# A change to a kernel

A Trainium2 kernel in Tile. Each change is traced through the code before it is run; then its result is given, and at the end why.

## The inputs

From the reference program:

~~~python
kernel_name = 'mk_cond_seq_d4_seqx_r4_7ec04a'
~~~

The reference program's inputs, by name, type and shape:

~~~text
x: float32 [4, 512, 256]
condB_gatescore: float32 [4]
itok_B_0_15: int32 [4]
itok_B_0_7: int32 [4]
itok_B_34_63: int32 [4]
fside_Bx16xSxS_0: float32 [4, 16, 512, 512]
mask_Bx1xSxS_bk0: bool [4, 1, 512, 512]
L0_cond_Wq: float32 [256, 256]
L0_cond_bq: float32 [256]
L0_cond_Wk: float32 [256, 256]
L0_cond_bk: float32 [256]
L0_cond_Wv: float32 [256, 256]
L0_cond_bv: float32 [256]
L0_cond_Wo: float32 [256, 256]
L0_cond_bo: float32 [256]
L0_cond_W1: float32 [256, 1024]
L0_cond_b1: float32 [1024]
L0_cond_W2: float32 [1024, 256]
L0_cond_b2: float32 [256]
L0_cond_gamma1: float32 [256]
L0_cond_beta1: float32 [256]
L0_cond_gamma2: float32 [256]
L0_cond_beta2: float32 [256]
L1_cond_down_W: float32 [64, 256]
L1_cond_down_b: float32 [64]
L1_cond_up_W: float32 [256, 64]
L1_cond_up_b: float32 [256]
L1_cond_expert_W: float32 [16, 64, 64]
L1_cond_expert_b: float32 [16, 64]
L1_cond_domain_emb: float32 [16, 64]
L1_cond_ln_gamma: float32 [256]
L1_cond_ln_beta: float32 [256]
L2_cond_Wi: float32 [8, 256, 1024]
L2_cond_bi: float32 [8, 1024]
L2_cond_Wo: float32 [8, 1024, 256]
L2_cond_bo: float32 [8, 256]
L2_cond_gamma: float32 [8, 256]
L2_cond_beta: float32 [8, 256]
L3_cond_W_ada: float32 [256, 512]
L3_cond_b_ada: float32 [512]
L3_cond_Wq: float32 [256, 256]
L3_cond_bq: float32 [256]
L3_cond_Wk: float32 [256, 256]
L3_cond_bk: float32 [256]
L3_cond_Wv: float32 [256, 256]
L3_cond_bv: float32 [256]
L3_cond_Wo: float32 [256, 256]
L3_cond_bo: float32 [256]
L3_cond_W1: float32 [256, 1024]
L3_cond_b1: float32 [1024]
L3_cond_W2: float32 [1024, 256]
L3_cond_b2: float32 [256]
L3_cond_g2: float32 [256]
L3_cond_beta2: float32 [256]
~~~

## The kernel

This version passes the check below. Parts that the changes do not touch are left out, as marked.

~~~python
import math
from contextlib import ExitStack
import numpy as np
import concourse.bass as bass
import concourse.tile as tile
from concourse import mybir
from concourse.masks import make_identity
from concourse._compat import with_exitstack
F32 = mybir.dt.float32
F32R = mybir.dt.float32r
BF16 = mybir.dt.bfloat16
I32 = mybir.dt.int32
U8 = mybir.dt.uint8
# ... lines 14 to 16 left out
B, T, D, H, DH, FF = 4, 512, 256, 16, 16, 1024
P = 128
NT = T // P
KT = D // P
FC = FF // P
# ... lines 22 to 28 stand in the diff
    nc = tc.nc
    sb = ctx.enter_context(tc.tile_pool(name="sb", bufs=1))
    psp = ctx.enter_context(tc.tile_pool(name="psp", bufs=1, space=bass.MemoryType.PSUM))
    drp = ctx.enter_context(tc.tile_pool(name="drp", bufs=1, space=bass.MemoryType.DRAM))
    cnt = [0]
    MARKS.clear()
    def mark(l):
        MARKS.append((nc.get_next_instruction_name(), l))
    def uid(s):
        cnt[0] += 1
        return f"{s}_{cnt[0]}"
    def st(shape, dt, tag, bufs=1):
        return sb.tile(shape, dt, tag=tag, name=uid(tag), bufs=bufs)
    def pt(shape, tag, bufs):
        return psp.tile(shape, F32, tag=tag, name=uid(tag), bufs=bufs)
    def mm_bank():
        return pt([P, 512], "mm", 2)
    ident = st([P, P], F32, "ident")
# ... lines 47 to 52 stand in the diff
    nc.gpsimd.memset(mhalf, -0.5)
    cmask = st([P, T], BF16, "cmask")
    nc.gpsimd.memset(cmask, 0.0)
    nc.gpsimd.affine_select(
        cmask[:, T - P :], cmask[:, T - P :], [[-1, P]], ALU.is_ge, NEG, base=0, channel_multiplier=1
# ... lines 58 to 62 left out
    def row_bcast(src, n, tag, bufs=1):
# ... lines 64 to 66 left out
    def split(hi, lo, src):
        nc.vector.tensor_copy(hi, src)
        nc.vector.tensor_tensor(lo, src, hi.bitcast(F32), ALU.subtract)
    def dh(ap):
        return ap.rearrange("p (h d) -> p d h", d=DH)
    def mm3(o, l, r, start, stop):
        nc.tensor.matmul(o, l[0], r[0], start=start, stop=False)
        nc.tensor.matmul(o, l[0], r[1], start=False, stop=False)
        nc.tensor.matmul(o, l[1], r[0], start=False, stop=stop)
# ... lines 76 to 82 stand in the diff
            hook(rv)
        if gamma is not None:
            for kk in range(k):
                nc.vector.tensor_scalar(
                    rv[:, kk], rv[:, kk], gamma[:, kk : kk + 1], 1.0 if scale is None else scale, ALU.mult, ALU.mult
                )
        elif scale is not None:
            nc.vector.tensor_scalar(rv, rv, scale, None, ALU.mult)
        hi = st([P, k, n], F32R, tag + "h")
        lo = st([P, k, n], F32R, tag + "l")
# ... lines 93 to 111 left out
        ps = mm_bank()
# ... lines 113 to 117 left out
    def fold_row(rv, k, beta, bias_b, tag):
        ps = mm_bank()
        for kk in range(k):
            nc.tensor.matmul(
                ps[:, :D], beta[:, kk : kk + 1].to_broadcast([P, P]), rv[:, kk, :], start=kk == 0, stop=kk == k - 1
            )
        o = st([P, D], F32, tag)
        nc.vector.tensor_tensor(o, ps[:, :D], bias_b, ALU.add)
        return o
    def spill(b):
        xs = drp.tile([T, D], F32, tag="xs", name=uid("xs"), bufs=4)
# ... lines 129 to 135 stand in the diff
        s6 = st([P, NT, 6], F32, "s6", 2)
        mv = st([P, NT, 2], F32, "mv", 3)
        for i in range(NT):
            nc.vector.bn_stats(s6[:, i], x[:, i])
            nc.vector.bn_aggr(mv[:, i], s6[:, i])
        ve = st([P, NT], F32, "ve", 2)
        nc.vector.tensor_scalar(ve, mv[:, :, 1], eps, None, ALU.add)
# ... lines 143 to 151 stand in the diff
    def ln_affine(h, x, eps, gam, bet):
        mv, rs = ln_stats(x, eps)
# ... lines 154 to 160 stand in the diff
            ps = mm_bank()
            for i in range(NT):
# ... lines 163 to 169 stand in the diff
        nc.gpsimd.memset(v, 0.0)
# ... lines 171 to 177 stand in the diff
            for f in range(KT):
                ps = mm_bank()
                for k in range(KT):
                    mm3(ps, sl(w, slice(None), k, slice(f * P, (f + 1) * P)), sl(hT, slice(None), k), k == 0, k == KT - 1)
                hml = st([P, 3, T], BF16, "qk", 2)
                r1 = st([P, T], F32, "g", 2)
                nc.scalar.activation(hml[:, 0], ps, AF.Identity, bias=bcol[:, f : f + 1])
                nc.vector.scalar_tensor_tensor(r1, ps, bcol[:, f : f + 1], hml[:, 0], ALU.add, ALU.subtract)
# ... lines 186 to 191 stand in the diff
        for i in range(NT):
            ps = mm_bank()
# ... lines 194 to 278 stand in the diff
            if hh % 2 == 1:
# ... lines 280 to 366 stand in the diff
        for x, k in enumerate(k_list):
# ... lines 368 to 378 stand in the diff
                for i in range(2):
                    o = acc[:, i]
                    ts_ = slice(i * P, (i + 1) * P)
                    beg, end = c == 0 and i == 0, c == FC - 1
# ... lines 383 to 425 stand in the diff
            def hook(rv):
                r["b"] = fold_cols(rv, beta, I[f"{pre}_b{c}"], f"A_fb{c}", sc or 1.0, c != "v")
            Wd[c] = load_w(w2d(I[f"{pre}_W{c}"], KT), KT, D, f"A_W{c}", gamma, sc, hook, c != "v")
            Wd["b" + c] = r["b"]
        bvf = r["b"]
        def hooko(rv):
            r["o"] = fold_row(rv, KT, bvf, bo, "A_fbo")
        Wd["o"] = load_w(w2d(I[f"{pre}_Wo"], KT), KT, D, "A_Wo", None, None, hooko)
        Wd["bo"] = r["o"]
# ... lines 435 to 441 stand in the diff
                hook(rv, n)
# ... lines 443 to 451 stand in the diff
                nc.vector.tensor_scalar(r2, r2, scale2, None, ALU.mult)
            w2.append((st([P, FC // 2, D], F32R, "F2h", 2), st([P, FC // 2, D], F32R, "F2l", 2)))
# ... lines 454 to 460 stand in the diff
            for f in range(4):
                for kk in range(KT):
                    nc.tensor.matmul(
                        ps[:, f : f + 1], rv[:, kk, f * P : (f + 1) * P], beta[:, kk : kk + 1],
                        start=kk == 0, stop=kk == KT - 1,
                    )
            nc.vector.tensor_tensor(b1[:, 4 * n : 4 * n + 4], ps[:, :4], b1[:, 4 * n : 4 * n + 4], ALU.add)
        Wd["w1"], Wd["w2"] = load_ffn(
            w2d(I[f"{pre}_W1"], KT), w2d(I[f"{pre}_W2"], FC), gamma, hook, 0.5 if sig else None
        )
        if sig:
            b17 = st([P, FC], F32, "F_b17")
            nc.vector.tensor_scalar(b17, b1, 0.851, None, ALU.mult)
            Wd["b1"] = (b1, b17)
# ... lines 475 to 521 stand in the diff
        for k in range(KT):
            nc.tensor.transpose(ps[:, k * A : (k + 1) * A], dw[:, k * P : (k + 1) * P], ident[:A, :A])
        dwt = st([P, KT, A], F32, "g", 2)
# ... lines 525 to 531 stand in the diff
        for k in range(KT):
            nc.tensor.transpose(ps[:A, k * P : (k + 1) * P], uw[:, k], ident)
        uwt = st([A, D], F32, "g", 2)
        nc.scalar.copy(uwt, ps[:A, :D])
        W1["up"] = (st([A, D], F32R, "uwh"), st([A, D], F32R, "uwl"))
        split(*W1["up"], uwt)
# ... lines 538 to 557 left out
        for b in range(B):
# ... lines 559 to 566 left out
            we = st([A, A], F32, "we", 1)
            nc.vector.tensor_scalar(we, ident[:A, :A], inv[:, b : b + 1], None, ALU.mult)
            nc.vector.scalar_tensor_tensor(we, ps[:A, :A], val[:, b : b + 1], we, ALU.mult, ALU.add)
            pair = (st([A, A], F32R, f"weh{b}"), st([A, A], F32R, f"wel{b}"))
            split(*pair, we)
            bb = st([A, 1], F32, f"ebb{b}")
# ... lines 573 to 582 stand in the diff
        g = st([P, T], F32, "g", 2)
# ... lines 584 to 590 stand in the diff
        gh2 = st([P, T], F32R, "gh", 2)
# ... lines 592 to 614 stand in the diff
            I["L2_cond_Wi"][dsl].rearrange("e (k p) n -> p (e k) n", p=P),
            I["L2_cond_Wo"][dsl].rearrange("e (k p) n -> p (e k) n", p=P),
            None,
        )
        b1 = st([P, FC], F32, "E_b1", 2)
        nc.sync.dma_start(b1, I["L2_cond_bi"][dsl].rearrange("e (n p) -> p (e n)", p=P))
# ... lines 621 to 639 stand in the diff
        ids = st([P, B], I32, "ids3")
        nc.sync.dma_start(ids, I["itok_B_34_63"].partition_broadcast(P))
        tf = st([P, B], F32, "tf")
        nc.vector.tensor_copy(tf, ids)
        q0 = st([P, B], F32, "q0")
        qh = st([P, B], BF16, "q0h")
# ... lines 646 to 657 left out
        nf = st([P, B], F32, "nf")
# ... lines 659 to 662 left out
        for n in range(2):
# ... lines 664 to 674 left out
            nc.vector.tensor_tensor(y, y, nf, ALU.add)
            nc.vector.tensor_scalar(y, y, 3.14159, -3.14159, ALU.min, ALU.max)
            nc.scalar.activation(s[:, n], y, AF.Sin)
        th = st([P, 2, B], F32, "th3")
        nc.scalar.activation(th, s, AF.Tanh, scale=0.5)
        nc.vector.tensor_scalar(th, th, 0.5, 0.5, ALU.mult, ALU.add)
# ... lines 681 to 687 stand in the diff
        nc.sync.dma_start(bb, I["L3_cond_b_ada"].partition_broadcast(P))
        ps = mm_bank()
        for k in range(KT):
            nc.tensor.matmul(ps, W3["emb"][:, k, b : b + 1].to_broadcast([P, P]), wa[:, k], start=k == 0, stop=k == KT - 1)
        ss = st([P, 2, D], F32, "z", 1)
        nc.vector.tensor_tensor(ss.rearrange("p n d -> p (n d)"), ps, bb, ALU.add)
# ... lines 694 to 770 stand in the diff
                               "gamma1", "beta1", "gamma2", "beta2")],
    *[f"L1_cond_{n}" for n in ("down_W", "down_b", "up_W", "up_b", "expert_W", "expert_b", "domain_emb",
                               "ln_gamma", "ln_beta")],
    *[f"L2_cond_{n}" for n in ("Wi", "bi", "Wo", "bo", "gamma", "beta")],
    *[f"L3_cond_{n}" for n in ("W_ada", "b_ada", "Wq", "bq", "Wk", "bk", "Wv", "bv", "Wo", "bo", "W1", "b1",
                               "W2", "b2", "g2", "beta2")],
]
def kernel(**inputs):
# ... lines 779 to 781 left out
    half = D // 2
    arrays = {n: np.ascontiguousarray(inputs[n]) for n in _INS}
    arrays["mask_Bx1xSxS_bk0"] = arrays["mask_Bx1xSxS_bk0"].view(np.int32)
    arrays["freqs"] = np.exp(
        np.arange(half, dtype=np.float32) * np.float32(-math.log(10000.0) / (half - 1))
    ).astype(np.float32)
    I = {}
    feed = {}
    for n, a in arrays.items():
# ... lines 791 to 797 stand in the diff
~~~

## The check

Each version is built for the chip and then run in the instruction-level simulator with its race detector on. The run must end, and the outputs must be finite and agree with the reference within bounds. A version can fail by a data race, a semaphore race, a deadlock, NaN or inf, wrong values, a read of memory that it has not written, or a refusal by the build. The simulator fills memory that was never written with NaN and refuses most reads of bytes that still belong to an earlier tile. Tile gives a tile its slot at its first write; tiles of one tag take their slots in the order in which the code first writes them, while other ready work may be reordered; a deadlock over slots is found when the kernel is built.

## Change 1, to the kernel above

~~~diff
--- before.py
+++ after.py
@@ -22,7 +22,8 @@
 A = 64
 NEG = -1.0e30
 LOOK, LAG = 3, 2
-AHEAD = 0
+CLAG = 22
+BURST = 4
 MARKS = []
 @with_exitstack
 def kernel_body(ctx, tc, I, out):
@@ -47,6 +48,8 @@
     make_identity(nc, ident)
     negid = st([P, P], BF16, "negid")
     nc.scalar.mul(negid, ident, NEG)
+    identb = st([P, P], BF16, "identb")
+    nc.vector.tensor_copy(identb, ident)
     one1 = st([1, 1], F32, "one1")
     nc.gpsimd.memset(one1, 1.0)
     mhalf = st([P, NT], F32, "mhalf")
@@ -76,7 +79,7 @@
     def sl(pair, *idx):
         return tuple(t[idx] for t in pair)
     def load_w(src, k, n, tag, gamma=None, scale=None, hook=None, perm=False):
-        raw = st([P, 1024], F32, "wst", 2)
+        raw = st([P, 1024], F32, "wst", 1)
         rv = raw[:, : k * n].rearrange("p (k n) -> p k n", n=n)
         nc.sync.dma_start(rv, src)
         if hook is not None:
@@ -129,7 +132,7 @@
         nc.sync.dma_start(xs.rearrange("(i p) d -> p i d", p=P), X[b])
         X[b] = xs
     def fetch(b):
-        x = st([P, NT, D], F32, "X", 3)
+        x = st([P, NT, D], F32, "X", 2)
         nc.sync.dma_start(x, X[b].rearrange("(i p) d -> p i d", p=P))
         X[b] = x
     def ln_stats(x, eps):
@@ -143,9 +146,10 @@
         rs = st([P, NT], F32, "rs", 3)
         nc.gpsimd.tensor_tensor(rs, ve, mhalf, ALU.pow)
         return mv, rs
-    def ln_plain(x, eps):
+    def ln_plain(x, eps, h=None):
         mv, rs = ln_stats(x, eps)
-        h = st([P, NT, D], F32, "act", 2)
+        if h is None:
+            h = st([P, NT, D], F32, "act", 3)
         for i in range(NT):
             nc.gpsimd.tensor_scalar(h[:, i], x[:, i], mv[:, i, 0:1], rs[:, i : i + 1], ALU.subtract, ALU.mult)
         return h
@@ -154,7 +158,7 @@
         for i in range(NT):
             nc.vector.scalar_tensor_tensor(h[:, i], x[:, i], mv[:, i, 0:1], gam, ALU.subtract, ALU.mult)
             nc.vector.scalar_tensor_tensor(h[:, i], h[:, i], rs[:, i : i + 1], bet, ALU.mult, ALU.add)
-    def trans_split(h):
+    def trans_split(h, r):
         hi = st([P, KT, T], F32R, "hTh", 2)
         lo = st([P, KT, T], F32R, "hTl", 2)
         for k in range(KT):
@@ -163,7 +167,8 @@
                 nc.tensor.transpose(ps[:, i * P : (i + 1) * P], h[:, i, k * P : (k + 1) * P], ident)
             nc.scalar.copy(hi[:, k], ps)
             nc.vector.tensor_tensor(lo[:, k], ps, hi[:, k].bitcast(F32), ALU.subtract)
-        return hi, lo
+            yield 0.43, False
+        r.append((hi, lo))
     vaug = []
     for j in range(2):
         v = st([P, NT, 18, 17], F32, f"vaug{j}")
@@ -171,7 +176,7 @@
         nc.gpsimd.memset(v[:, :, 0:16, 16:17], 1.0)
         vaug.append(v)
     vcount = [0]
-    def qkv(hT, W):
+    def qkv(hT, W, res):
         scr = []
         for n, (w, bcol) in enumerate(((W["q"], W["bq"]), (W["k"], W["bk"]))):
             s = drp.tile([3, D, T], BF16, tag=f"scr{n}", name=uid("scr"), bufs=2)
@@ -186,6 +191,7 @@
                 nc.gpsimd.tensor_scalar(hml[:, 1], r1, 1.0, None, ALU.mult)
                 nc.vector.tensor_tensor(hml[:, 2], r1, hml[:, 1], ALU.subtract)
                 nc.sync.dma_start(s[:, f * P : (f + 1) * P, :].rearrange("c p t -> p c t"), hml)
+                yield 1.28, False
             scr.append(s)
         va = vaug[vcount[0] % 2]
         vcount[0] += 1
@@ -194,85 +200,129 @@
             for k in range(KT):
                 mm3(ps[:, :D], sl(hT, slice(None), k, slice(i * P, (i + 1) * P)), sl(W["v"], slice(None), k), k == 0, k == KT - 1)
             nc.scalar.copy(va[:, i, 0:16, 0:16], ps[:, :D].rearrange("p (h d) -> p h d", d=DH))
-        return scr[0], scr[1], va
+            yield 0.64, False
+        res.append((scr[0], scr[1], va))
     kstk = []
-    for j in range(2):
+    for j in range(3):
         k_ = st([99, 4, T], BF16, f"kst{j}")
         nc.gpsimd.memset(k_[96:99], 1.0)
         kstk.append(k_)
     kcount = [0]
     def load_stack(qs, ks, g):
-        qst = st([99, 4, T], BF16, "qst", 2)
-        kst = kstk[kcount[0] % 2]
+        qst = st([99, 4, T], BF16, "qst", 3)
+        kst = kstk[kcount[0] % 3]
         kcount[0] += 1
         qv, kv = (z.rearrange("c (d h) t -> (c d) h t", h=H)[:, 4 * g : 4 * g + 4] for z in (qs, ks))
+        for r0, n in ((0, 48), (48, 32), (80, 16)):
+            nc.sync.dma_start(kst[r0 : r0 + n], kv[:n])
         for r0, c in ((0, 0), (16, 0), (32, 0), (48, 1), (64, 1), (80, 2)):
             nc.sync.dma_start(qst[r0 : r0 + 16], qv[16 * c : 16 * c + 16])
-        for r0, n in ((0, 48), (48, 32), (80, 16)):
-            nc.sync.dma_start(kst[r0 : r0 + n], kv[:n])
         return qst, kst
-    def normalise(av, g, ctxt):
-        avs = st([P, T], F32, "avs", 1)
-        nc.scalar.copy(avs, av)
-        ps = pt([P, 512], "pt", 2)
-        for i in range(NT):
-            nc.tensor.transpose(ps[:, i * P : (i + 1) * P], avs[:, i * P : (i + 1) * P], ident)
-        pv = ps.rearrange("p (i h e) -> p i h e", i=NT, h=4)
-        rc = st([P, NT, 4, 1], F32, "rc", 2)
-        nc.vector.reciprocal(rc, pv[:, :, :, 16:17])
-        for i in range(NT):
+    class Attention:
+        look = LOOK
+        def __init__(self, b, qkva):
+            self.b = b
+            self.qkva = qkva
+            self.nf = self.nb = 0
+            self.late = []
+            self.stk, self.PT = {}, {}
+            self.av = None
+        def begin(self):
+            self.qs, self.ks, va = self.qkva[self.b]
+            self.vf = va.rearrange("p i h e -> p i (h e)")
+            self.ctxt = st([P, NT, D], F32, "ctx", 2)
+        def ready(self):
+            return self.b in self.qkva
+        def front(self):
+            if self.nf == 0:
+                self.begin()
+            n = self.nf
+            self.nf += 1
+            mark(f"{self.name}.{self.b}")
+            if n % 16 == 0:
+                self.stk[n // 16] = load_stack(self.qs, self.ks, n // 16)
+            self.fill(n // 16, n % 16 // 4, n % 4)
+        def can_front(self, look):
+            return self.nf < 64 and self.nf - self.nb < look and self.ready()
+        def back(self):
+            mark(f"{self.name}.{self.b}")
+            n = self.nb
+            self.nb += 1
+            self.late = [(k - 1, f) for k, f in self.late]
+            for k, f in self.late:
+                if k == 0:
+                    f()
+            self.late = [(k, f) for k, f in self.late if k > 0]
+            if n < 64:
+                self.weigh(n // 16, n % 16 // 4, n % 4)
+            m = n - LAG
+            if 0 <= m < 64 and m % 4 == 3:
+                g, i = m // 16, m % 16 // 4
+                if i == 0:
+                    self.av = pt([P, 512], "av", 1)
+                self.gather(g, i)
+                if i == NT - 1:
+                    avs = st([P, T], F32, "g", 2)
+                    nc.scalar.copy(avs, self.av)
+                    self.late.append((2, lambda: self.normalise(avs, g)))
+        def done(self):
+            return self.nb >= 64 + LAG and not self.late
+        def normalise(self, avs, g):
+            ps = pt([P, 512], "pt", 2)
+            for i in range(NT):
+                nc.tensor.transpose(ps[:, i * P : (i + 1) * P], avs[:, i * P : (i + 1) * P], ident)
+            pv = ps.rearrange("p (i h e) -> p i h e", i=NT, h=4)
+            rc = st([P, NT, 4, 1], F32, "rc", 2)
+            nc.vector.reciprocal(rc, pv[:, :, :, 16:17])
             nc.vector.tensor_tensor(
-                ctxt[:, i, 64 * g : 64 * g + 64].rearrange("p (h d) -> p h d", d=DH),
-                pv[:, i, :, 0:16],
-                rc[:, i].to_broadcast([P, 4, DH]),
+                self.ctxt[:, :, 64 * g : 64 * g + 64].rearrange("p i (h d) -> p i h d", d=DH),
+                pv[:, :, :, 0:16],
+                rc.to_broadcast([P, NT, 4, DH]),
                 ALU.mult,
             )
-    def causal_attention(qkva):
-        qs, ks, va = qkva
-        vflat = va.rearrange("p i h e -> p i (h e)")
-        ctxt = st([P, NT, D], F32, "ctx", 1)
-        stk, mxs, PTs, av = {}, {}, {}, {}
-        def peak(g, n):
-            i, hh = n // 4, n % 4
-            if n == 0:
-                stk[g] = load_stack(qs, ks, g)
-                mxs[g] = st([P, NT, 4], F32, "mx4", 2)
-            qst, kst = stk[g]
+    class Causal(Attention):
+        name = "att0"
+        look = CLAG
+        def fill(self, g, i, hh):
+            if (i, hh) == (0, 0):
+                self.mx = st([P, NT, 4], F32, "mx4", 2)
+            qst, kst = self.stk[g]
             w = (i + 1) * P
             ps = pt([P, 512], "s", 2)
             nc.tensor.matmul(ps[:, :w], qst[:96, hh, i * P : w], kst[:96, hh, :w], start=True, stop=True)
             nc.vector.tensor_tensor_reduce(
                 ps[:, :w], ps[:, :w], cmask[:, T - w :], -1.0, 3.0e38, ALU.add, ALU.min,
-                accum_out=mxs[g][:, i, hh : hh + 1],
+                accum_out=self.mx[:, i, hh : hh + 1],
             )
-            if n == 15:
-                mx = mxs.pop(g)
-                b16 = st([P, 2, NT, 4], BF16, "mb", 2)
-                m3 = st([P, NT, 3, 4], F32, "m3", 2)
+            if (i, hh) == (NT - 1, 3):
+                m3 = st([P, NT, 4, 3], BF16, "m3", 2)
                 r = st([P, NT, 4], F32, "mr", 2)
-                nc.vector.tensor_copy(b16[:, 0], mx)
-                nc.vector.tensor_copy(m3[:, :, 0], b16[:, 0])
-                nc.vector.tensor_tensor(r, mx, b16[:, 0], ALU.subtract)
-                nc.vector.tensor_copy(b16[:, 1], r)
-                nc.vector.tensor_copy(m3[:, :, 1], b16[:, 1])
-                nc.vector.tensor_tensor(m3[:, :, 2], r, b16[:, 1], ALU.subtract)
-                ps = pt([P, 512], "s", 2)
-                for j in range(NT):
-                    nc.tensor.transpose(
-                        ps[:12, j * P : (j + 1) * P], m3[:, j].rearrange("p y h -> p (y h)"), ident
-                    )
-                mr = st([12, T], BF16, "mrow", 1)
-                nc.scalar.copy(mr, ps[:12])
-                sc = drp.tile([12, T], BF16, tag="mscr", name=uid("mscr"), bufs=2)
-                nc.sync.dma_start(sc, mr)
-                nc.sync.dma_start(qst[96:99], sc.rearrange("(y h) t -> y h t", y=3))
-        def weigh(g, n):
-            c, hh = n // 4, n % 4
-            qst, kst = stk[g]
+                nc.vector.tensor_copy(m3[:, :, :, 0], self.mx)
+                nc.vector.tensor_tensor(r, self.mx, m3[:, :, :, 0], ALU.subtract)
+                nc.vector.tensor_copy(m3[:, :, :, 1], r)
+                nc.vector.tensor_tensor(m3[:, :, :, 2], r, m3[:, :, :, 1], ALU.subtract)
+                self.m3 = m3
+        def peaks(self, g, hh):
+            ps = pt([P, 512], "pt", 2)
+            for i in range(NT):
+                nc.tensor.matmul(
+                    ps[96:99, i * P : (i + 1) * P], self.m3[:, i, hh], identb, start=True, stop=True,
+                    tile_position=(0, 96),
+                )
+            nc.scalar.copy(self.stk[g][0][96:99, hh], ps[96:99])
+        def front(self):
+            super().front()
+            n = self.nf - 1
+            if n >= 16 and 2 <= n % 16 < 6:
+                self.peaks(n // 16 - 1, n % 16 - 2)
+            if n == 63:
+                self.late += [(k + 2, lambda k=k: self.peaks(3, k)) for k in range(4)]
+        def weigh(self, g, c, hh):
+            qst, kst = self.stk[g]
             w = T - c * P
             if hh % 2 == 0:
-                PTs[(g, c, hh // 2)] = st([P, 2, T], F32, "PT", 3)
-            PT = PTs[(g, c, hh // 2)]
+                self.PT[(g, c, hh // 2)] = st([P, 2, T], F32, "PT", 3)
+            PT = self.PT[(g, c, hh // 2)]
             ps = pt([P, 512], "pt", 2)
             nc.tensor.matmul(ps[:, :w], kst[:, hh, c * P : (c + 1) * P], qst[:, hh, c * P :], start=True, stop=True)
             nc.scalar.activation(PT[:, hh % 2, :w], ps[:, :w], AF.Exp)
@@ -280,87 +330,71 @@
                 nc.gpsimd.affine_select(
                     PT[:, :, :P], PT[:, :, :P], [[0, 2], [1, P]], ALU.is_ge, 0.0, base=0, channel_multiplier=-1
                 )
-        def gather(g, c):
-            if c == 0:
-                av[g] = pt([P, 512], "av", 1)
+        def gather(self, g, c):
             for hh in range(4):
                 h = 4 * g + hh
                 nc.tensor.matmul(
-                    av[g][32 * hh : 32 * hh + 32, c * P :],
-                    vflat[:, c, 17 * h : 17 * h + 32],
-                    PTs[(g, c, hh // 2)][:, hh % 2, : T - c * P],
+                    self.av[32 * hh : 32 * hh + 32, c * P :],
+                    self.vf[:, c, 17 * h : 17 * h + 32],
+                    self.PT[(g, c, hh // 2)][:, hh % 2, : T - c * P],
                     start=c == 0, stop=c == NT - 1, tile_position=(0, 32 * hh), skip_group_check=True,
                 )
-            if c == NT - 1:
-                normalise(av[g], g, ctxt)
-        for n in range(16 * 5 + AHEAD + 2):
-            if n < 64:
-                peak(n // 16, n % 16)
-            m = n - 16 - AHEAD
-            if 0 <= m < 64:
-                weigh(m // 16, m % 16)
-            m -= 2
-            if 0 <= m < 64 and m % 4 == 3:
-                gather(m // 16, m % 16 // 4)
-        return ctxt
-    def attention(qkva, bias, mask):
-        qs, ks, va = qkva
-        vflat = va.rearrange("p i h e -> p i (h e)")
-        ctxt = st([P, NT, D], F32, "ctx", 1)
-        stk, avs_, scs, PTs = {}, {}, {}, {}
-        def first(t):
-            g, i, hh = t
-            if (i, hh) == (0, 0):
-                stk[g] = load_stack(qs, ks, g)
-            if hh % 2 == 0:
-                sc2 = st([P, 2, T], F32, "stage", 5)
-                h0 = 4 * g + hh
-                nc.sync.dma_start(sc2, bias[h0 : h0 + 2, i * P : (i + 1) * P, :].rearrange("h q k -> q h k"))
-                scs[t] = sc2[:, 0]
-                scs[(g, i, hh + 1)] = sc2[:, 1]
-            sc = scs[t]
-            qst, kst = stk[g]
+    class Biased(Attention):
+        name = "att3"
+        def begin(self):
+            super().begin()
+            b = self.b
+            m8 = st([P, NT, T // 4], I32, "qk", 2)
+            nc.sync.dma_start(m8, I["mask_Bx1xSxS_bk0"][b, 0].rearrange("(i p) k -> p i k", p=P))
+            self.mk = st([P, NT, T], BF16, "mk", 1)
+            nc.vector.tensor_copy(
+                self.mk.rearrange("p i k -> p (i k)"), m8.rearrange("p i k -> p (i k)").bitcast(U8)
+            )
+            self.sc = {}
+            self.nload = 0
+        def load(self):
+            n = self.nload
+            self.nload += 2
+            if n >= 64:
+                return
+            g, i, hh = n // 16, n % 16 // 4, n % 4
+            t = st([P, 2, T], F32, "stage", 5)
+            h0 = 4 * g + hh
+            nc.sync.dma_start(
+                t, I["fside_Bx16xSxS_0"][self.b, h0 : h0 + 2, i * P : (i + 1) * P, :].rearrange("h q k -> q h k")
+            )
+            self.sc[n], self.sc[n + 1] = t[:, 0], t[:, 1]
+        def fill(self, g, i, hh):
+            n = 16 * g + 4 * i + hh
+            while self.nload <= n:
+                self.load()
+            qst, kst = self.stk[g]
+            sc = self.sc[n]
             ps = pt([P, 512], "s", 2)
-            nc.tensor.matmul(ps, negid, mask[:, i], start=True, stop=False)
+            nc.tensor.matmul(ps, negid, self.mk[:, i], start=True, stop=False)
             nc.tensor.matmul(ps, qst[:96, hh, i * P : (i + 1) * P], kst[:96, hh], start=False, stop=True)
             mx = st([P, 1], F32, "mx", 5)
             nc.vector.tensor_tensor_reduce(sc, ps, sc, -1.0, 3.0e38, ALU.add, ALU.min, accum_out=mx)
             nc.gpsimd.tensor_scalar(sc, sc, -1.0, mx, ALU.mult, ALU.add)
-        def second(t):
-            g, i, hh = t
-            sc = scs.pop(t)
+        def weigh(self, g, i, hh):
+            sc = self.sc.pop(16 * g + 4 * i + hh)
             if hh % 2 == 0:
-                PTs[(g, i, hh // 2)] = st([P, 2, T], F32, "PT", 3)
-            PT = PTs[(g, i, hh // 2)]
+                self.PT[(g, i, hh // 2)] = st([P, 2, T], F32, "PT", 3)
+            PT = self.PT[(g, i, hh // 2)]
             pp = pt([P, 512], "pt", 2)
             for c in range(NT):
                 nc.tensor.transpose(pp[:, c * P : (c + 1) * P], sc[:, c * P : (c + 1) * P], ident)
             nc.scalar.activation(PT[:, hh % 2], pp, AF.Exp)
-        def third(g, i):
-            if i == 0:
-                avs_[g] = pt([P, 512], "av", 1)
-            av = avs_[g]
+        def gather(self, g, i):
             for c in range(NT):
                 for hh in range(4):
                     h = 4 * g + hh
                     nc.tensor.matmul(
-                        av[32 * hh : 32 * hh + 32, i * P : (i + 1) * P],
-                        vflat[:, c, 17 * h : 17 * h + 32],
-                        PTs[(g, i, hh // 2)][:, hh % 2, c * P : (c + 1) * P],
+                        self.av[32 * hh : 32 * hh + 32, i * P : (i + 1) * P],
+                        self.vf[:, c, 17 * h : 17 * h + 32],
+                        self.PT[(g, i, hh // 2)][:, hh % 2, c * P : (c + 1) * P],
                         start=c == 0, stop=c == NT - 1, tile_position=(0, 32 * hh),
                     )
-            if i == NT - 1:
-                normalise(av, g, ctxt)
-        todo = [(g, i, hh) for g in range(4) for i in range(NT) for hh in range(4)]
-        for n in range(len(todo) + LOOK + LAG):
-            if n < len(todo):
-                first(todo[n])
-            if 0 <= n - LOOK < len(todo):
-                second(todo[n - LOOK])
-            m = n - LOOK - LAG
-            if 0 <= m < len(todo) and m % 4 == 3:
-                third(*todo[m][:2])
-        return ctxt
     def proj_tok(lT, w, i, k_list):
         ps = mm_bank()
         n = len(k_list)
@@ -368,11 +402,31 @@
             mm3(ps[:, :D], sl(lT, slice(None), k, slice(i * P, (i + 1) * P)), sl(w, slice(None), k), x == 0, x == n - 1)
         return ps[:, :D]
     def ffn(hT, w1, w2, b1, kind, finish):
-        pend = []
-        def second(half, cc, gh, gl):
-            if cc == 0:
-                accs[half] = pt([P, 2, D], "acc", 1)
-            acc = accs[half]
+        def up(half, cc):
+            tk = slice(half * 256, half * 256 + 256)
+            ps = mm_bank().rearrange("p (u t) -> p u t", u=2)
+            for u in range(2):
+                c = 2 * cc + u
+                cs = slice((c % 4) * P, (c % 4 + 1) * P)
+                for k in range(KT):
+                    mm3(ps[:, u], sl(w1[c // 4], slice(None), k, cs), sl(hT, slice(None), k, tk), k == 0, k == KT - 1)
+            g = st([P, 2, 256], F32, "g", 2)
+            gh = st([P, 2, 256], F32R, "gh", 2)
+            gl = st([P, 2, 256], F32R, "gl", 2)
+            hb = g if kind == "gelu" else st([P, 2, 256], F32, "hb", 1)
+            for u in range(2):
+                c = 2 * cc + u
+                if kind == "gelu":
+                    nc.scalar.activation(g[:, u], ps[:, u], AF.Gelu, bias=b1[:, c : c + 1])
+                else:
+                    nc.scalar.activation(g[:, u], ps[:, u], AF.Tanh, bias=b1[1][:, c : c + 1], scale=0.851)
+                    nc.scalar.activation(hb[:, u], ps[:, u], AF.Identity, bias=b1[0][:, c : c + 1])
+            if kind != "gelu":
+                nc.vector.scalar_tensor_tensor(g, g, 1.0, hb, ALU.add, ALU.mult)
+            nc.scalar.copy(gh, g)
+            nc.vector.tensor_tensor(gl, g, gh.bitcast(F32), ALU.subtract)
+            return gh, gl
+        def down(acc, cc, gh, gl):
             for u in range(2):
                 c = 2 * cc + u
                 wh, wl = w2[c // 4][0][:, c % 4], w2[c // 4][1][:, c % 4]
@@ -383,43 +437,25 @@
                     nc.tensor.matmul(o, gh[:, u, ts_], wh, start=beg, stop=False, skip_group_check=True)
                     nc.tensor.matmul(o, gh[:, u, ts_], wl, start=False, stop=False, skip_group_check=True)
                     nc.tensor.matmul(o, gl[:, u, ts_], wh, start=False, stop=end, skip_group_check=True)
-            if cc == FC // 2 - 1:
-                for i in range(2):
-                    finish(2 * half + i, acc[:, i])
-        accs = {}
         for half in range(2):
-            tk = slice(half * 256, half * 256 + 256)
+            acc = None
+            last = None
             for cc in range(FC // 2):
-                ps = mm_bank().rearrange("p (u t) -> p u t", u=2)
-                for u in range(2):
-                    c = 2 * cc + u
-                    cs = slice((c % 4) * P, (c % 4 + 1) * P)
-                    for k in range(KT):
-                        mm3(ps[:, u], sl(w1[c // 4], slice(None), k, cs), sl(hT, slice(None), k, tk), k == 0, k == KT - 1)
-                g = st([P, 2, 256], F32, "g", 2)
-                gh = st([P, 2, 256], F32R, "gh", 2)
-                gl = st([P, 2, 256], F32R, "gl", 2)
-                if kind == "gelu":
-                    for u in range(2):
-                        nc.scalar.activation(g[:, u], ps[:, u], AF.Gelu, bias=b1[:, 2 * cc + u : 2 * cc + u + 1])
+                new = up(half, cc)
+                yield 1.28, True
+                if acc is None:
+                    acc = pt([P, 2, D], "acc", 1)
                 else:
-                    z = st([P, 2, 256], F32, "z", 1)
-                    for u in range(2):
-                        c = 2 * cc + u
-                        nc.scalar.activation(g[:, u], ps[:, u], AF.Tanh, bias=b1[1][:, c : c + 1], scale=0.851)
-                        nc.scalar.activation(z[:, u], ps[:, u], AF.Identity, bias=b1[0][:, c : c + 1])
-                    nc.gpsimd.tensor_scalar(g, g, 1.0, 1.0, ALU.mult, ALU.add)
-                    nc.vector.tensor_tensor(g, z, g, ALU.mult)
-                nc.scalar.copy(gh, g)
-                nc.vector.tensor_tensor(gl, g, gh.bitcast(F32), ALU.subtract)
-                pend.append((half, cc, gh, gl))
-                if len(pend) > 1:
-                    second(*pend.pop(0))
-        second(*pend.pop(0))
+                    down(acc, cc - 1, *last)
+                    yield 1.28, cc < FC // 2 - 1
+                last = new
+            down(acc, FC // 2 - 1, *last)
+            for i in range(2):
+                finish(2 * half + i, acc[:, i])
+            yield 1.28, False
     w2d = lambda a, k: a.rearrange("(k p) n -> p k n", p=P)
     W0 = {}
     def prep_attn(pre, Wd, gamma, beta):
-        mark("prep")
         bo = row_bcast(I[f"{pre}_bo"], D, "z")
         r = {}
         for c, sc in (("q", 0.25), ("k", None), ("v", None)):
@@ -435,7 +471,7 @@
     def load_ffn(src1, src2, gamma, hook=None, scale2=None):
         w1, w2 = [], []
         for n in range(2):
-            raw = st([P, 1024], F32, "wst", 2)
+            raw = st([P, 1024], F32, "wst", 1)
             rv = raw.rearrange("p (k n) -> p k n", n=FF // 2)
             nc.sync.dma_start(rv, src1[:, :, n * 512 : n * 512 + 512])
             if hook is not None:
@@ -443,9 +479,9 @@
             if gamma is not None:
                 for k in range(KT):
                     nc.vector.tensor_scalar(rv[:, k], rv[:, k], gamma[:, k : k + 1], None, ALU.mult)
-            w1.append((st([P, KT, FF // 2], F32R, "F1h", 3), st([P, KT, FF // 2], F32R, "F1l", 3)))
+            w1.append((st([P, KT, FF // 2], F32R, "F1h", 2), st([P, KT, FF // 2], F32R, "F1l", 2)))
             split(*w1[-1], rv)
-            raw = st([P, 1024], F32, "wst", 2)
+            raw = st([P, 1024], F32, "wst", 1)
             r2 = raw.rearrange("p (k n) -> p k n", n=D)
             nc.sync.dma_start(r2, src2[:, 4 * n : 4 * n + 4])
             if scale2 is not None:
@@ -454,7 +490,6 @@
             split(*w2[-1], r2)
         return w1, w2
     def prep_ffn(pre, Wd, gamma, beta, sig):
-        mark("prep")
         b1 = col_load(I[f"{pre}_b1"], FC, "F_b1")
         def hook(rv, n):
             ps = mm_bank()
@@ -475,47 +510,44 @@
         else:
             Wd["b1"] = b1
         Wd["b2"] = row_bcast(I[f"{pre}_b2"], D, "F_b2")
-    X, XA, Q, C = {}, {}, {}, {}
+    X, XA, Q0, Q3 = {}, {}, {}, {}
     gate = row_bcast(I["condB_gatescore"], B, "gate")
     def l0_pre(b):
-        mark(f"l0pre.{b}")
-        x = st([P, NT, D], F32, "act", 2)
+        x = st([P, NT, D], F32, "act", 3)
         nc.sync.dma_start(x, I["x"][b].rearrange("(i p) d -> p i d", p=P))
-        h = ln_plain(x, 1e-5)
-        hT = trans_split(h)
-        Q[b] = qkv(hT, W0)
-    def l0_att(b):
-        mark(f"l0att.{b}")
-        C[b] = causal_attention(Q[b])
+        ln_plain(x, 1e-5, x)
+        r = []
+        yield from trans_split(x, r)
+        yield from qkv(r[0], W0, r)
+        Q0[b] = r[1]
     def l0_post(b):
-        mark(f"wo.{b}")
-        c = C[b]
-        x = st([P, NT, D], F32, "X", 3)
+        x = st([P, NT, D], F32, "X", 2)
         nc.sync.dma_start(x, I["x"][b].rearrange("(i p) d -> p i d", p=P))
         X[b] = x
-        cT = trans_split(c)
-        x1 = st([P, NT, D], F32, "act", 2)
-        for i in range(NT):
-            ps = proj_tok(cT, W0["o"], i, range(KT))
-            nc.vector.tensor_tensor(x1[:, i], ps, W0["bo"], ALU.add)
-            nc.gpsimd.tensor_tensor(x1[:, i], x[:, i], x1[:, i], ALU.add)
+        r = []
+        yield from trans_split(att0[b].ctxt, r)
+        x1 = st([P, NT, D], F32, "act", 3)
+        for i in range(NT):
+            nc.gpsimd.tensor_tensor(x1[:, i], x[:, i], W0["bo"], ALU.add)
+            ps = proj_tok(r[0], W0["o"], i, range(KT))
+            nc.vector.tensor_tensor(x1[:, i], ps, x1[:, i], ALU.add)
+            yield 0.64, False
         XA[b] = x1
     def l0_ffn(b):
-        mark(f"l0_ffn.{b}")
         x, x1 = X[b], XA[b]
-        hT = trans_split(ln_plain(x1, 1e-5))
+        r = []
+        yield from trans_split(ln_plain(x1, 1e-5), r)
         for i in range(NT):
             nc.gpsimd.tensor_tensor(x1[:, i], x1[:, i], x[:, i], ALU.subtract)
             nc.gpsimd.tensor_tensor(x1[:, i], x1[:, i], W0["b2"], ALU.add)
         def finish(i, acc):
             nc.vector.tensor_tensor(x1[:, i], acc, x1[:, i], ALU.add)
             nc.vector.scalar_tensor_tensor(x[:, i], x1[:, i], gate[:, b : b + 1], x[:, i], ALU.mult, ALU.add)
-        ffn(hT, W0["w1"], W0["w2"], W0["b1"], "gelu", finish)
+        yield from ffn(r[0], W0["w1"], W0["w2"], W0["b1"], "gelu", finish)
         spill(b)
     W1 = {}
     def prep_l1():
-        mark("prep")
-        raw = st([P, 1024], F32, "wst", 2)
+        raw = st([P, 1024], F32, "wst", 1)
         dw = raw[:A, :D]
         nc.sync.dma_start(dw, I["L1_cond_down_W"])
         ps = mm_bank()
@@ -525,7 +557,7 @@
         nc.scalar.copy(dwt, ps[:, : KT * A].rearrange("p (k a) -> p k a", a=A))
         W1["down"] = (st([P, KT, A], F32R, "dwh"), st([P, KT, A], F32R, "dwl"))
         split(*W1["down"], dwt)
-        raw = st([P, 1024], F32, "wst", 2)
+        raw = st([P, 1024], F32, "wst", 1)
         uw = raw[:, : KT * A].rearrange("p (k a) -> p k a", a=A)
         nc.sync.dma_start(uw, I["L1_cond_up_W"].rearrange("(k p) a -> p k a", p=P))
         ps = mm_bank()
@@ -573,10 +605,11 @@
             nc.vector.scalar_tensor_tensor(bb, eb[:, 0:1], val[:, b : b + 1], eb[:, 1:2], ALU.mult, ALU.add)
             W1["ex"].append((pair, bb))
     def l1(b):
-        mark(f"l1.{b}")
         fetch(b)
         x = X[b]
-        xT = trans_split(x)
+        r = []
+        yield from trans_split(x, r)
+        xT = r[0]
         ps = mm_bank()
         for k in range(KT):
             mm3(ps[:A], sl(W1["down"], slice(None), k), sl(xT, slice(None), k), k == 0, k == KT - 1)
@@ -584,7 +617,9 @@
         nc.scalar.activation(g[:A], ps[:A], AF.Gelu, bias=W1["db"])
         gh = st([P, T], F32R, "gh", 2)
         gl = st([P, T], F32R, "gl", 2)
-        split(gh[:A], gl[:A], g[:A])
+        nc.scalar.copy(gh[:A], g[:A])
+        nc.vector.tensor_tensor(gl[:A], g[:A], gh[:A].bitcast(F32), ALU.subtract)
+        yield 1.28, False
         pair, bb = W1["ex"][b]
         ps = mm_bank()
         mm3(ps[:A], pair, (gh[:A], gl[:A]), True, True)
@@ -592,23 +627,25 @@
         gl2 = st([P, T], F32R, "gl", 2)
         nc.scalar.activation(gh2[:A], ps[:A], AF.Identity, bias=bb)
         nc.vector.scalar_tensor_tensor(gl2[:A], ps[:A], bb, gh2[:A].bitcast(F32), ALU.add, ALU.subtract)
-        xr = st([P, NT, D], F32, "act", 2)
+        xr = st([P, NT, D], F32, "act", 3)
         for i in range(NT):
             nc.gpsimd.tensor_tensor(xr[:, i], x[:, i], W1["ub"], ALU.add)
+        yield 0.64, False
+        for i in range(NT):
             ps = mm_bank()
             ts_ = slice(i * P, (i + 1) * P)
             mm3(ps[:, :D], (gh2[:A, ts_], gl2[:A, ts_]), W1["up"], True, True)
             nc.vector.tensor_tensor(xr[:, i], ps[:, :D], xr[:, i], ALU.add)
+            yield 0.32, False
         ln_affine(x, xr, 1e-5, W1["g"], W1["be"])
+        spill(b)
     W2 = {}
     def prep_l2_idx():
         ids = st([1, B], I32, "ids2")
         nc.sync.dma_start(ids, I["itok_B_0_7"].rearrange("(o b) -> o b", o=1))
         nc.vector.tensor_scalar(ids, ids, 0, 7, ALU.max, ALU.min)
         W2["ids"] = ids
-    def l2(b):
-        mark(f"l2.{b}")
-        x = X[b]
+    def l2_weights(b):
         rv = nc.sync.value_load(W2["ids"][0:1, b : b + 1], min_val=0, max_val=7)
         dsl = bass.ds(rv, 1)
         w1, w2 = load_ffn(
@@ -621,19 +658,24 @@
         rows = st([P, 3, D], F32, "E_rows", 1)
         for n, nm in enumerate(("bo", "gamma", "beta")):
             nc.sync.dma_start(rows[:, n], I[f"L2_cond_{nm}"][dsl].rearrange("e d -> (e d)").partition_broadcast(P))
-        xT = trans_split(x)
-        xr = st([P, NT, D], F32, "act", 2)
+        W2[b] = w1, w2, b1, rows
+    def l2(b):
+        w1, w2, b1, rows = W2[b]
+        fetch(b)
+        x = X[b]
+        r = []
+        yield from trans_split(x, r)
+        xr = st([P, NT, D], F32, "act", 3)
         for i in range(NT):
             nc.gpsimd.tensor_tensor(xr[:, i], x[:, i], rows[:, 0], ALU.add)
         def finish(i, acc):
             nc.vector.tensor_tensor(xr[:, i], acc, xr[:, i], ALU.add)
-        ffn(xT, w1, w2, b1, "gelu", finish)
+        yield from ffn(r[0], w1, w2, b1, "gelu", finish)
         ln_affine(x, xr, 1e-12, rows[:, 1], rows[:, 2])
     W3 = {}
     half = D // 2
     freqs = np.exp(np.arange(half, dtype=np.float32) * np.float32(-math.log(10000.0) / (half - 1))).astype(np.float32)
     def prep_ada():
-        mark("prep")
         fr = st([P, 1], F32, "fr")
         io = st([P, 1], F32, "io")
         nc.sync.dma_start(fr, I["freqs"].rearrange("(p o) -> p o", o=1))
@@ -681,7 +723,7 @@
         nc.vector.tensor_tensor(s, s, th, ALU.mult)
         W3["emb"] = s
     def ada(b):
-        raw = st([P, 1024], F32, "wst", 2)
+        raw = st([P, 1024], F32, "wst", 1)
         wa = raw[:, : KT * 2 * D].rearrange("p (k n) -> p k n", n=2 * D)
         nc.sync.dma_start(wa, w2d(I["L3_cond_W_ada"], KT))
         bb = st([P, 2 * D], F32, "g", 2)
@@ -694,77 +736,128 @@
         nc.vector.tensor_scalar(ss[:, 0], ss[:, 0], 1.0, None, ALU.add)
         return ss
     def l3_pre(b):
-        mark(f"l3pre.{b}")
         ss = ada(b)
         x = X[b]
         ln_affine(x, x, 1e-5, ss[:, 0], ss[:, 1])
-        hT = trans_split(x)
-        Q[b] = qkv(hT, W3)
-    def l3_att(b):
-        mark(f"l3att.{b}")
-        m8 = st([P, NT, T // 4], I32, "qk", 2)
-        nc.sync.dma_start(m8, I["mask_Bx1xSxS_bk0"][b, 0].rearrange("(i p) k -> p i k", p=P))
-        mk = st([P, NT, T], BF16, "mk", 1)
-        nc.vector.tensor_copy(mk.rearrange("p i k -> p (i k)"), m8.rearrange("p i k -> p (i k)").bitcast(U8))
-        C[b] = attention(Q[b], I["fside_Bx16xSxS_0"][b], mk)
+        r = []
+        yield from trans_split(x, r)
+        yield from qkv(r[0], W3, r)
+        spill(b)
+        Q3[b] = r[1]
     def l3_post(b):
-        mark(f"wo.{b}")
-        x, c = X[b], C[b]
-        cT = trans_split(c)
+        fetch(b)
+        x = X[b]
+        r = []
+        yield from trans_split(att3[b].ctxt, r)
         for i in range(NT):
             nc.gpsimd.tensor_tensor(x[:, i], x[:, i], W3["bo"], ALU.add)
-            ps = proj_tok(cT, W3["o"], i, range(KT))
+            ps = proj_tok(r[0], W3["o"], i, range(KT))
             nc.vector.tensor_tensor(x[:, i], ps, x[:, i], ALU.add)
+            yield 0.64, False
         spill(b)
     def l3_ffn(b):
-        mark(f"l3_ffn.{b}")
         fetch(b)
         x = X[b]
-        hT = trans_split(ln_plain(x, 1e-5))
+        r = []
+        yield from trans_split(ln_plain(x, 1e-5), r)
         for i in range(NT):
             nc.gpsimd.tensor_tensor(x[:, i], x[:, i], W3["b2"], ALU.add)
         def finish(i, acc):
             nc.vector.tensor_tensor(x[:, i], acc, x[:, i], ALU.add)
             nc.sync.dma_start(out[b, i * P : (i + 1) * P, :], x[:, i])
-        ffn(hT, W3["w1"], W3["w2"], W3["b1"], "sig", finish)
+        yield from ffn(r[0], W3["w1"], W3["w2"], W3["b1"], "tanh", finish)
+    def call(f, *a):
+        f(*a)
+        return
+        yield
+    def chain(*gens):
+        for label, g in gens:
+            mark(label)
+            for y in g:
+                yield y
+                mark(label)
+    def mix(a, b):
+        live = [a, b]
+        while live:
+            for g in list(live):
+                while True:
+                    try:
+                        y = next(g)
+                    except StopIteration:
+                        live.remove(g)
+                        break
+                    yield y
+                    if not y[1]:
+                        break
+    def run(att, nxt, dense, total):
+        spent = 0.0
+        def ahead(extra=0):
+            if att is None:
+                if nxt is not None and nxt.can_front(nxt.look + extra):
+                    nxt.front()
+            elif att.can_front(att.look + extra):
+                att.front()
+            elif att.nf >= 64 and nxt is not None:
+                held = 4 - att.nb // 16 + (nxt.nf + 15) // 16
+                left = 64 - att.nb if nxt.look > 8 else 0
+                if (nxt.nf % 16 or held < 3) and nxt.can_front(nxt.look + extra - left):
+                    nxt.front()
+        def step():
+            nonlocal dense, spent
+            while dense is not None:
+                try:
+                    cost, more = next(dense)
+                except StopIteration:
+                    dense = None
+                    return
+                spent += cost
+                ahead(more and BURST)
+                if not more:
+                    return
+        while att is not None and not att.done():
+            ahead()
+            if att.nb < 64 and att.nf - att.nb < min(att.look, 64 - att.nb):
+                continue
+            att.back()
+            while dense is not None and spent < total * att.nb / 64:
+                step()
+        while dense is not None:
+            step()
     cols = {k: col_load(I[k], KT, k) for k in (
         "L0_cond_gamma1", "L0_cond_beta1", "L0_cond_gamma2", "L0_cond_beta2", "L3_cond_g2", "L3_cond_beta2")}
+    att0 = [Causal(b, Q0) for b in range(B)]
+    att3 = [Biased(b, Q3) for b in range(B)]
+    ring = tc.manual_schedule(engines={mybir.EngineType.Activation})
+    ring.__enter__()
     prep_attn("L0_cond", W0, cols["L0_cond_gamma1"], cols["L0_cond_beta1"])
-    l0_pre(0)
-    l0_att(0)
-    l0_pre(1)
-    prep_ffn("L0_cond", W0, cols["L0_cond_gamma2"], cols["L0_cond_beta2"], False)
-    prep_ada()
-    prep_l1()
-    prep_l2_idx()
-    l0_att(1)
-    l0_post(0)
-    l0_ffn(0)
-    l0_pre(2)
-    l0_att(2)
-    l0_post(1)
-    l0_ffn(1)
-    l0_pre(3)
-    l0_att(3)
-    l0_post(2)
-    l0_ffn(2)
-    l0_post(3)
-    prep_attn("L3_cond", W3, None, None)
-    l0_ffn(3)
-    l1(0)
-    l2(0)
-    l3_pre(0)
-    for b in range(B):
-        l3_att(b)
-        if b < B - 1:
-            l1(b + 1)
-            l2(b + 1)
-            l3_pre(b + 1)
-        else:
-            prep_ffn("L3_cond", W3, cols["L3_cond_g2"], cols["L3_cond_beta2"], True)
-        l3_post(b)
-    for b in range(B):
-        l3_ffn(b)
+    run(None, None, chain(("pre0.0", l0_pre(0))), 0)
+    def rest():
+        prep_ffn("L0_cond", W0, cols["L0_cond_gamma2"], cols["L0_cond_beta2"], False)
+        yield 1.0, False
+        prep_ada()
+        prep_l1()
+        prep_l2_idx()
+        yield 1.0, False
+    run(att0[0], att0[1], chain(("pre0.1", l0_pre(1)), ("prep", rest())), 12)
+    for b in range(1, 3):
+        run(att0[b], att0[b + 1], chain(
+            (f"pre0.{b + 1}", l0_pre(b + 1)), (f"post0.{b - 1}", l0_post(b - 1)), (f"ffn0.{b - 1}", l0_ffn(b - 1))), 33)
+    run(att0[3], None, chain(("post0.2", l0_post(2)), ("ffn0.2", l0_ffn(2)),
+                             ("prep", call(prep_attn, "L3_cond", W3, None, None))), 25)
+    run(None, None, mix(chain(("post0.3", l0_post(3)), ("ffn0.3", l0_ffn(3)), ("prep", call(l2_weights, 0))),
+                        chain(("l1.0", l1(0)), ("l1.1", l1(1)))), 0)
+    run(None, att3[0], mix(chain(("l2.0", l2(0)), ("pre3.0", l3_pre(0)), ("prep", call(l2_weights, 1))),
+                           chain(("l1.2", l1(2)), ("l1.3", l1(3)))), 0)
+    run(att3[0], att3[1], chain(("l2.1", l2(1)), ("prep", call(l2_weights, 2)), ("pre3.1", l3_pre(1))), 31)
+    run(att3[1], att3[2], chain(("l2.2", l2(2)), ("prep", call(l2_weights, 3)), ("pre3.2", l3_pre(2)),
+                                ("post3.0", l3_post(0))), 34)
+    run(att3[2], att3[3], chain(
+        ("l2.3", l2(3)), ("prep", call(prep_ffn, "L3_cond", W3, cols["L3_cond_g2"], cols["L3_cond_beta2"], True)),
+        ("pre3.3", l3_pre(3)), ("post3.1", l3_post(1))), 34)
+    run(att3[3], None, chain(("post3.2", l3_post(2)), ("ffn3.0", l3_ffn(0)), ("ffn3.1", l3_ffn(1)),
+                             ("ffn3.2", l3_ffn(2))), 66)
+    run(None, None, chain(("post3.3", l3_post(3)), ("ffn3.3", l3_ffn(3))), 0)
+    ring.__exit__(None, None, None)
 _INS = [
     "x", "condB_gatescore", "itok_B_0_15", "itok_B_0_7", "itok_B_34_63", "fside_Bx16xSxS_0", "mask_Bx1xSxS_bk0",
     *[f"L0_cond_{n}" for n in ("Wq", "bq", "Wk", "bk", "Wv", "bv", "Wo", "bo", "W1", "b1", "W2", "b2",
@@ -791,7 +884,7 @@
         feed[f"in_{n}_dram"] = a
         I[n] = nc.dram_tensor(f"in_{n}_dram", a.shape, mybir.dt.from_np(a.dtype), kind="ExternalInput").ap()
     out = nc.dram_tensor("out_0_dram", (B, T, D), F32, kind="ExternalOutput").ap()
-    with tile.TileContext(nc) as tc:
+    with tile.TileContext(nc, schedule_with_timeline_sim=True) as tc:
         kernel_body(tc, I, out)
     r = run_bass_kernel_spmd(nc, [feed], core_ids=[0])
     return r.results[0]["out_0_dram"]
~~~

### Trace

1. The hunks, in order.
 - Constants: `AHEAD` goes; `CLAG = 22`, `BURST = 4` come.
 - `identb` is added, a bf16 copy of `ident`.
 - Tag `wst` goes 2 to 1, `X` 3 to 2, `act` 2 to 3, `ctx` 1 to 2, `F1h`/`F1l` 3 to 2. `avs` moves into tag `g`; `mb`, `mrow` and `mscr` go; `z` in the FFN becomes `hb`.
 - `trans_split`, `qkv`, `ffn` and the layer functions become generators that yield `(cost, more)`.
 - `kstk` has three stacks, `qst` three slots.
 - Attention becomes classes with `front`/`back`; the causal row maxima reach `qst[96:99]` by matmul (`peaks`) instead of through DRAM.
 - `normalise` uses one wide multiply.
 - `l2_weights` is split from `l2`; more `spill`/`fetch`.
 - `chain`, `mix` and `run` set the order; Activation is under `manual_schedule`; the context gets `schedule_with_timeline_sim=True`.

2. Space. Per partition: `identb` +256 B, third `kst` +4096, third `qst` +4096, `act` +4096, `ctx` +4096, `hb` +2048. Against that: `X` -4096, `wst` -4096, `F1h` and `F1l` -4096 each, `avs` -2048, `mrow` -1024, and small falls in `mb` and `m3`. The sum is slightly negative. PSUM tags are mm 2, s 2, pt 2, av 1, acc 1: eight banks, which is what the Trainium skill's PSUM page gives per partition.

3. `peaks`: `self.m3[:, i, hh]` is [128, 3] bf16, `identb` is [128, 128] bf16, output `ps[96:99, ...]` with `tile_position=(0, 96)`. The column tile matches the output's start partition, and `gather` already uses 96 at hh = 3. Four `start=True` writes go to different columns of one bank. The PSUM page says such a start clears bits, not data, so earlier columns stay. The result is the transposed hi/mid/low split, already bf16, so the copy to `qst[96:99, hh]` is exact. Row order y = 0, 1, 2 equals the old one. `m3` is wholly written by three DVE writes. Legal and equal.

4. Do the rows 96:99 exist before `weigh` reads `qst[:, hh]`? Group g's peaks are emitted at fronts 16g+18 to 16g+21. `back` number 16g runs only when `att.nf - att.nb >= min(22, 64 - nb)`, so nf >= 16g+22 for g < 3: front 16g+21 is done, exactly enough. For g = 3 the calls go to `late` with counts 2 to 5 at front 63. That front is emitted before back 42 at the latest; backs 43 to 46 run them, and group 3 is first weighed at back 48. Closed.

5. Can `kst` be overwritten before a reader that comes later in the code? Its three stacks are fixed tiles, so an early overwrite would give wrong values. Group 3 loads at nf = 48 only if 48 - nb < 26, so nb >= 23; group 0 ended at 16. For the next attention's group 0, kcount 4 picks stack 1, att's group 1; `held < 3` needs `nb // 16 >= 2`, so nb >= 32. Its group 1 needs nb >= 48, its group 2 nb >= 64. Each matches the end of the evicted group. `qst` follows the same count.

6. `run` loop: can `continue` spin? If nf - nb < min(look, 64-nb), then nf < 64 and `can_front(look)` holds provided `ready()`. Each Q entry is set by a chain drained in the previous run. `call` is a generator because of its unreachable `yield`. No spin.

7. `vaug` alternates: pre(b+2) rewrites the buffer of att b only after `att.done()`, which needs nb >= 66 and thus all gathers. The layer-3 counts 4 to 7 keep the parity.

8. Biased attention: `mk` has one slot. The next one begins only when `att.nf >= 64`, so all mask reads of the old are emitted. Stage pairs: seven outstanding units of att take up to four; seven of nxt at the same time would take four more, beyond five slots. Would this lock? The extra fills would wait for att's later transposes in `weigh`. Those need `pt`, `PT` and an Exp; fills contain no ACT instruction, so the ordered ACT stream does not sit behind them. DVE and PE may take other ready work. It would wait and continue.

9. `PT`: gather m = 3 comes after weigh 5, so pairs 0, 1, 2 are live: three slots. `avs` holds one `g` slot until two backs later; dense code holds one `g` at a time across no yield. Two slots suffice.

10. `gh`/`gl` under `mix`. In the second mix, `l2(0)`'s half 1 bursts after `l1(2)` wrote `gh2`, which lives through four later yields. Then up(1) needs a third slot. It can take gh0's, freed by `down(acc, 0)`, which is emitted after up(1) but does not need gh1; its acc was freed by `finish` of half 0. The ACT copy waits, PE runs down(0), and the copy goes on. No cycle.

11. The sharpest reorder: `prep_attn` for L3 ends the chain of `att0[3]`, while `l0_post(3)`, later, still reads `W0["o"]` and `W0["bo"]`. Tags `A_Woh`, `A_Wol` and `A_fbo` have one slot by default. Since a release depends on all accessors, nothing is clobbered; is it a deadlock? `fold_row` holds one mm bank until `A_fbo` is free. That needs only four gpsimd adds of `l0_post(3)`, fed by a DMA into X and a free act slot. The `Wo` split then waits for the four projections, which use `att0[3].ctxt`, `hTh` and mm banks, none owned by the blocked writes. The one `wst` slot stays taken, but its next user, `l2_weights(0)`, follows `ffn0.3`. `fold_row` and `split` show no ACT instruction. Lines 93 to 111, which finish `load_w`, are left out. On the printed lines there is no cycle.

12. Weights: `l2_weights(b)` always follows the FFN that used the previous F1/F2 pair, and `prep_ffn` for L3 follows `l2.3`. `E_rows` likewise. `wst` at one slot is used one raw at a time in the printed code.

13. X, act: at most two X tiles are live (one per mixed chain) and three act tiles (x1, h, xr). `ctx`: att b and att b-1 only, as post(b-1) lies in run b or the final run.

14. Arithmetic: `normalise` uses three free dimensions with one PSUM input. `(g+1)*hb` with `b1`, `b17` and 0.5 on W2 is the old formula. `x + bo` before the projection is only a regrouping. `l0_pre` normalises x in place after its statistics.

15. Forecast: no fault is established. The riskiest new access is L3's rewrite of the `A_Wo` and `A_fbo` slots ahead of `l0_post(3)`; it closes because that function's adds and `proj_tok(r[0], W0["o"], ...)` need nothing the blocked writes own. The residual risk is a slot deadlock with ACT in fixed order. The version is expected to pass.

Verdict before the run: it passes the check (chance of passing: 72 in 100).

### Result

The version passed the check.

## Why change 1 passed

A near version deadlocked:

~~~text
DeadlockException: Deadlock detected!
Tile X_2259_10798 (needed by I-10799, InstDMACopy from kernel.py::136) is waiting for a slot of tag 'X' of pool 'sb' (bufs=2); all of that tag's slots are held by X_1881_8877, X_2210_10534.
Tile ctx_1861_8783 (needed by I-9411, InstTensorTensor from kernel.py::277) is waiting for a slot of tag 'ctx' of pool 'sb' (bufs=1); all of that tag's slots are held by ctx_1499_6970.
Tile F2h_2106_10039 (needed by I-10041, InstTensorCopy from kernel.py::71) is waiting for a slot of tag 'F2h' of pool 'sb' (bufs=2); all of that tag's slots are held by F2h_1754_8259, F2h_2100_10027.
[cut]
~~~

From that version to this one (the hunks that bear on the fault; 5 others are left out):

~~~diff
--- before.py
+++ after.py
@@ -231,5 +231,5 @@
             self.qs, self.ks, va = self.qkva[self.b]
             self.vf = va.rearrange("p i h e -> p i (h e)")
-            self.ctxt = st([P, NT, D], F32, "ctx", 1)
+            self.ctxt = st([P, NT, D], F32, "ctx", 2)
         def ready(self):
             return self.b in self.qkva
@@ -263,5 +263,5 @@
                 self.gather(g, i)
                 if i == NT - 1:
-                    avs = st([P, T], F32, "avs", 1)
+                    avs = st([P, T], F32, "g", 2)
                     nc.scalar.copy(avs, self.av)
                     self.late.append((2, lambda: self.normalise(avs, g)))
@@ -825,5 +828,5 @@
     att0 = [Causal(b, Q0) for b in range(B)]
     att3 = [Biased(b, Q3) for b in range(B)]
-    ring = tc.manual_schedule(engines={mybir.EngineType.PE, mybir.EngineType.Activation})
+    ring = tc.manual_schedule(engines={mybir.EngineType.Activation})
     ring.__enter__()
     prep_attn("L0_cond", W0, cols["L0_cond_gamma1"], cols["L0_cond_beta1"])
~~~

The place that could most easily have broken is `self.ctxt = st([P, NT, D], F32, "ctx", 2)`. A layer-3 attention writes its first `ctxt` columns while the previous one's `ctxt` still awaits `post3`.

In `run(att3[1], ...)`, group 0's `gather` ends at back 17 and `normalise` runs at back 19. The chain first spends 21.34 in `l2.2` and 8.54 in `pre3.2`, together 29.88. With total 34 that is not passed before nb = 57. So `post3.0`, whose `trans_split(att3[0].ctxt, r)` releases the old tile, is issued long after the new write. Two slots hold both tiles.

The near version had one slot. Its message names it: `ctx_1861_8783`, needed by an InstTensorTensor, likely `normalise`'s multiply, waits while `ctx_1499_6970` holds the only slot. There PE and Activation were both ordered, so later work likely queued behind it; the X and F2h waits are likely consequences. Which attention the ids belong to is not printed.

The deciding rule, a waiting tile needs a released slot of its tag, is in the message. The diff also frees PE's order and changes `avs`; whether `ctx` alone suffices is not run.

On a chip. No chip run of this version is shown, and a pass in the simulator leaves that open.

The trace in hindsight. The forecast was right. Step 13 decided it: "`ctx`: att b and att b-1 only" is the two-slot count that the near version lacked, though the step never showed why one slot fails, and step 15 called the `A_Wo` rewrite riskiest instead. Recounted: backs 43 to 46 in step 4, nb 32, 48 and 64 in step 5, and a net -768 bytes from step 2's main terms all hold. No step's conclusion is false here; step 13's "or the final run" is loose, since `post0.3` lies in the first mixed run, but its count of two stands. Step 11 rests partly on left-out lines 93 to 111. The pass settles, for this build, the slot doubts of steps 8, 10 and 11.

To carry over. When attention and the projection that consumes its output are interleaved, place by the cost counters the next attention's first output write against the previous output's last read, and count one slot per output alive between them.
